# A change to a kernel

A Trainium2 kernel in raw Bass for eight cores. Each change is traced through the code before it is run; then its result is given, and at the end why.

## The inputs

From the reference program:

~~~python
kernel_name = 'mk_prb_d1_jaxref_1024_f3efc2'
def setup_inputs(seed: int = 0):
    np.random.seed(seed)
    _w = jnp.asarray
    def _L0_attn_setup():
        import jax, jax.numpy as jnp
        import numpy as np
        NUM_HEADS = 16
        DIM = 1024
        HARMONICS = 32
        B, L = (2, 2048)
        def holo_linear(x, basis, phase, amp):
            resonance = jnp.einsum('bli,hi->blh', x, basis)
            w = amp * jnp.cos(phase)
            return jnp.einsum('blh,oh->blo', resonance, w)
        key = jax.random.key(seed)
        ks = jax.random.split(key, 13)
        two_pi = 2.0 * np.pi
        def make_proj(k0, k1):
            basis = jax.random.normal(k0, (HARMONICS, DIM), dtype=jnp.float32)
            basis = basis / jnp.linalg.norm(basis, axis=1, keepdims=True)
            phase = jax.random.normal(k1, (DIM, HARMONICS), dtype=jnp.float32) * two_pi
            amp = jnp.ones((DIM, HARMONICS), dtype=jnp.float32) / HARMONICS
            return (basis, phase, amp)
        x = jax.random.normal(ks[0], (B, L, DIM), dtype=jnp.float32)
        bq, pq, aq = make_proj(ks[1], ks[2])
        bk, pk, ak = make_proj(ks[3], ks[4])
        bv, pv, av = make_proj(ks[5], ks[6])
        bo, po, ao = make_proj(ks[7], ks[8])
        return {'x': x, 'basis_q': bq, 'phase_q': pq, 'amp_q': aq, 'basis_k': bk, 'phase_k': pk, 'amp_k': ak, 'basis_v': bv, 'phase_v': pv, 'amp_v': av, 'basis_o': bo, 'phase_o': po, 'amp_o': ao}
    _L0_attn_in = _L0_attn_setup()
    def _L0_ffn_setup():
        import jax, jax.numpy as jnp
        import numpy as np
        B, S, D = (1, 2048, 1024)
        E, K, F = (8, 2, 1408)
        NS = 2
        SCALE = 2.5
        def _swiglu_mlp(x, wg, wu, wd):
            return jax.nn.silu(x @ wg) * (x @ wu) @ wd
        key = jax.random.key(seed)
        ks = jax.random.split(key, 8)
        s = 0.02
        return {'hidden_states': jax.random.normal(ks[0], (B, S, D), jnp.float32), 'gate_w': jax.random.normal(ks[1], (E, D), jnp.float32) * s, 'w_gate': jax.random.normal(ks[2], (E, D, F), jnp.float32) * s, 'w_up': jax.random.normal(ks[3], (E, D, F), jnp.float32) * s, 'w_down': jax.random.normal(ks[4], (E, F, D), jnp.float32) * s, 'sw_gate': jax.random.normal(ks[5], (D, F * NS), jnp.float32) * s, 'sw_up': jax.random.normal(ks[6], (D, F * NS), jnp.float32) * s, 'sw_down': jax.random.normal(ks[7], (F * NS, D), jnp.float32) * s}
    _L0_ffn_in = _L0_ffn_setup()
    _d = {
        "L0_attn_x": _L0_attn_in["x"],
        "L0_attn_basis_q": _L0_attn_in["basis_q"],
        "L0_attn_phase_q": _L0_attn_in["phase_q"],
        "L0_attn_amp_q": _L0_attn_in["amp_q"],
        "L0_attn_basis_k": _L0_attn_in["basis_k"],
        "L0_attn_phase_k": _L0_attn_in["phase_k"],
        "L0_attn_amp_k": _L0_attn_in["amp_k"],
        "L0_attn_basis_v": _L0_attn_in["basis_v"],
        "L0_attn_phase_v": _L0_attn_in["phase_v"],
        "L0_attn_amp_v": _L0_attn_in["amp_v"],
        "L0_attn_basis_o": _L0_attn_in["basis_o"],
        "L0_attn_phase_o": _L0_attn_in["phase_o"],
        "L0_attn_amp_o": _L0_attn_in["amp_o"],
        "L0_ffn_gate_w": _L0_ffn_in["gate_w"],
        "L0_ffn_w_gate": _L0_ffn_in["w_gate"],
        "L0_ffn_w_up": _L0_ffn_in["w_up"],
        "L0_ffn_w_down": _L0_ffn_in["w_down"],
        "L0_ffn_sw_gate": _L0_ffn_in["sw_gate"],
        "L0_ffn_sw_up": _L0_ffn_in["sw_up"],
        "L0_ffn_sw_down": _L0_ffn_in["sw_down"],
    }
    _x0 = _d["L0_attn_x"]
    _d["L0_attn_x"] = jax.random.normal(jax.random.fold_in(jax.random.key(seed), 1), (8, 2048, 1024), dtype=_x0.dtype)
    del _x0
    return _d
~~~

## The kernel

This version passes the check below. Parts that the changes do not touch are left out, as marked.

~~~python
import numpy as np
from contextlib import ExitStack
import concourse.bass as bass
import concourse.mybir as mybir
from concourse.bass_utils import run_bass_kernel_spmd
F32 = mybir.dt.float32
BF16 = mybir.dt.bfloat16
I32 = mybir.dt.int32
U32 = mybir.dt.uint32
AF = mybir.ActivationFunctionType
ALU = mybir.AluOpType
AX = mybir.AxisListType.X
T = 2048
D = 1024
NC8 = 8
NT = 16
NTG = 4
HARM = 32
E = 8
FE = 1408
NFM = 11
# ... lines 22 to 28 left out
MAIN_T = 8
OV = 4
# ... lines 31 to 36 stand in the diff
PX_STEP = 24
OH_STEP = 40
def tiles_of(u):
    return MAIN_T if u < E else OV_T
def tile0(u):
    return u * MAIN_T if u < E else E * MAIN_T + (u - E) * OV_T
# ... lines 43 to 48 left out
    for k, it in enumerate(items):
        into[first + (k * (last - first)) // n].append(it)
def fill_plan():
    plan = [[] for _ in range(NSTEP + 1)]
    def gu(half):
# ... lines 54 to 58 left out
    def down(tg):
# ... lines 60 to 81 left out
        self.at = {}
# ... lines 83 to 89 left out
    def up(self, *event):
        self.n += 1
        if event:
            self.marks.at[(self.name,) + event] = self.n
        return self.n
def build_once(M):
# ... lines 96 to 101 left out
    amp = {p: nc.dram_tensor(f"amp_{p}", [D, HARM], F32, kind="ExternalInput")
           for p in "qkvo"}
    gate_w_h = nc.dram_tensor("gate_w", [E, D], F32, kind="ExternalInput")
    w_gate_h = nc.dram_tensor("w_gate", [E, D, FE], F32, kind="ExternalInput")
    w_up_h = nc.dram_tensor("w_up", [E, D, FE], F32, kind="ExternalInput")
    w_down_h = nc.dram_tensor("w_down", [E, FE, D], F32, kind="ExternalInput")
# ... lines 108 to 115 stand in the diff
    K0 = 204800
    ident_bf = at("ident_bf", [128, 128], BF16, K0)
    ident_f = at("ident_f", [128, 128], F32, K0 + 256)
    wTo = at("wTo", [128, D], BF16, K0 + 768)
    Cpad = at("Cpad", [128, 4 * 128], BF16, K0 + 2816)
    rv = at("rv", [128, NT * HARM], BF16, K0 + 3840)
# ... lines 122 to 139 stand in the diff
    Pt = [at(f"Pt{b}", [128, 1024], BF16, 176128 + 2048 * b) for b in range(4)]
    resO = at("resO", [128, T], BF16, 184320)
# ... lines 142 to 184 left out
    Q2 = Q1 + 64 * len(c16)
    i16 = [at(f"i16_{k}", [128, 16], I32, Q2 + 64 * k) for k in range(2)]
# ... lines 187 to 193 stand in the diff
    V32 = {n: at("v_" + n, [128, OV * E], F32, Q5 + 128 * k) for k, n in enumerate(v32)}
    Q6 = Q5 + 128 * len(v32)
    v4 = ("any", "ev", "mv", "t")
    V4 = {n: at("v4_" + n, [128, OV], F32, Q6 + 32 * k) for k, n in enumerate(v4)}
# ... lines 198 to 205 stand in the diff
    tq2 = at("tq2", [128, NTILE], F32, Q7 + 1184)
    iotaT = at("iotaT", [128, NTILE], F32, Q7 + 1504)
    Q8 = Q7 + 1824
    mb = at("mb", [128, 128], BF16, Q8)
    low = at("low", [128, 128], BF16, Q8 + 256)
    ones128 = at("ones128", [128, 128], BF16, Q8 + 512)
# ... lines 212 to 228 stand in the diff
    q_lg = s0.enter_context(nc.psum_tensor("q_lg", [128, 512], F32))
    q_rq = s0.enter_context(nc.psum_tensor("q_rq", [128, 512], F32))
# ... lines 231 to 242 left out
    dn_bank = (p_dn, p_gu[2], p_gu[1], p_gu[0], p_dn, p_gu[2], p_dn, p_gu[2])
# ... lines 244 to 247 left out
    before = {}
    held = [None, None]
    for s, it in flat:
        b = bank_of(it)
        before[it] = held[b]
# ... lines 253 to 261 left out
    with ExitStack() as st_sem:
        def sem(name):
            return st_sem.enter_context(nc.semaphore(name))
        pe_done = sem("pe_done")
        vec_done = sem("vec_done")
        act_done = sem("act_done")
        pool_done = sem("pool_done")
        phases_in = sem("phases_in")
        basis_in = sem("basis_in")
        x_in = [sem(f"x_in{b}") for b in range(4)]
        xn_sent = [sem(f"xn_sent{b}") for b in range(2)]
        gu_in = [sem(f"gu_in{b}") for b in range(3)]
        dw_in = sem("dw_in")
# ... lines 275 to 283 stand in the diff
                    e.wait_ge(act_done, M["act", "hi", i - 4])
                    e.wait_ge(pool_done, M["pool", "xf", i - 4])
                e.dma_start(x_t[i % 4][:, :], x_h[i * 128:(i + 1) * 128, :]
                            ).then_inc(x_in[i % 4], 16)
                if i >= 3:
                    j = i - 3
                    e.wait_ge(act_done, M["act", "hi", j])
                    e.dma_start(xn_h[j * 128:(j + 1) * 128, :], hi_t[j % 2][:, :]
                                ).then_inc(xn_sent[j % 2], 16)
            for j in range(NT - 3, NT):
# ... lines 294 to 299 stand in the diff
                b = i % 2
                e.wait_ge(vec_done, M["vec", "evac", ("D", i, 1, 2)])
                e.dma_start(out_h[i * 128:(i + 1) * 128, :], xo[b][:, :]
                            ).then_inc(out_sent[b], 16)
                if i + 2 < NT:
# ... lines 305 to 320 stand in the diff
            for k, p in enumerate("qkvo"):
# ... lines 322 to 331 left out
            for i in range(NT):
                b = i % 2
                g.wait_ge(vec_done, M["vec", "stat", i])
                if i >= 2:
                    g.wait_ge(pool_done, M["pool", "lo", i - 2])
                C.up("xf", i)
                g.tensor_scalar(xf_t[b][:, :], x_t[i % 4][:, :], rs_t[b][:, :], nm_t[b][:, :],
                                ALU.mult, ALU.add).then_inc(pool_done, 1)
                g.wait_ge(pool_done, C.n)
# ... lines 341 to 344 left out
                g.tensor_tensor(lo_t[b][:, :], xf_t[b][:, :], hi_t[b][:, :], ALU.subtract
                                ).then_inc(pool_done, 1)
# ... lines 347 to 350 left out
            for name, tile, pat, mult, first in (
                    ("idxB", v3(R_["idxB"]), [[0, 16], [1, 8]], 0, int(BIG)),
# ... lines 353 to 364 stand in the diff
                     [[0, OV], [128, OV_T]], 0, 0)):
                C.up("route_consts")
                g.iota(tile, pat, base=first, channel_multiplier=mult,
                       allow_small_or_imprecise_dtypes=True).then_inc(pool_done, 1)
            for k in range(3, 2 * NGRP):
                kk = k - 3
                half, c = kk // NGRP, (kk % NGRP) * 2 + 1
                g.wait_ge(pe_done, M["pe", "item", ("U", c, 2 * half + 1)])
                load_group(k)
                if k == 8:
                    g.wait_ge(vec_done, M["vec", "tables"])
                    g.wait_ge(pe_done, M["pe", "item", ("OH", NT - 1)])
                    for q in range(2):
                        g.dma_start(
                            Dw[:, q * 11 * D:(q + 1) * 11 * D].rearrange("p (c d) -> p c d", c=11),
                            sw_down_h[q * FE:(q + 1) * FE, :].rearrange("(c p) d -> p c d", p=128)
                        ).then_inc(dw_in, 16)
            def load_gu(u):
                b = u % 2
                if u < E:
                    for w, h in ((wG, w_gate_h), (wU, w_up_h)):
# ... lines 386 to 446 stand in the diff
                for t in range(tiles_of(u)):
# ... lines 448 to 459 stand in the diff
                if C.n:
                    v.wait_ge(vec_done, C.n)
            v.wait_ge(pool_done, M["pool", "iota2d"])
# ... lines 463 to 468 left out
            C.up()
# ... lines 470 to 475 stand in the diff
            v.memset(Cpad[:], 0.0).then_inc(vec_done, 1)
# ... lines 477 to 650 left out
            def routing():
# ... lines 652 to 775 left out
                v.tensor_single_scalar(E8["ov"][:], E8["n"][:], 1024.0, ALU.is_gt
                                       ).then_inc(vec_done, 1)
# ... lines 778 to 782 left out
                v.tensor_tensor(E8["ov"][:], E8["ov"][:], E8["t"][:], ALU.add).then_inc(vec_done, 1)
# ... lines 784 to 789 left out
                    v.tensor_tensor(E8["vo"][:, e_:e_ + 1], E8["vo"][:, e_ - 1:e_],
                                    E8["ov"][:, e_ - 1:e_], ALU.add).then_inc(vec_done, 1)
                own()
                C.up()
                v.tensor_scalar(E8["bo"][:], E8["vo"][:], float(OV_T), float(E * MAIN_T - MAIN_T),
                                ALU.mult, ALU.add).then_inc(vec_done, 1)
# ... lines 796 to 805 left out
                    v.tensor_tensor(v3(wk), v3(mk), e3(E8["e8"]), ALU.mult).then_inc(vec_done, 1)
# ... lines 807 to 811 left out
                    v.tensor_tensor(v3(wk), v3(mk), e3(E8["bo"]), ALU.mult).then_inc(vec_done, 1)
# ... lines 813 to 845 left out
                for i in range(NT):
                    for k in range(2):
                        b_, s_, w_ = ("b1", "s1", "w1") if k == 0 else ("b2", "s2", "w2")
                        o = (2 * i + k) % 4
                        if i >= 2:
                            v.wait_ge(pe_done, M["pe", "item", ("OH", i - 2)])
# ... lines 852 to 858 left out
                        for q, val in enumerate(vals):
                            C.up("onehot", i)
                            v.tensor_scalar(V[o][:, q * NTILE:(q + 1) * NTILE],
                                            R_["iotaR"][:, 0:NTILE], c[s_][:, i:i + 1], val,
                                            ALU.is_equal, ALU.mult).then_inc(vec_done, 1)
                    if i:
                        v.wait_ge(pe_done, M["pe", "item", ("OH", i - 1)])
# ... lines 866 to 873 left out
                v.wait_ge(pe_done, M["pe", "item", ("OH", NT - 1)])
# ... lines 875 to 884 left out
                v.tensor_single_scalar(tq[:], accT[:, N:2 * N], 0.5, ALU.is_lt).then_inc(vec_done, 1)
# ... lines 886 to 895 left out
                v.scalar_tensor_tensor(tq2[:], tq[:], SKIP, tf[:], ALU.mult, ALU.add
# ... lines 897 to 904 stand in the diff
                own()
                C.up()
                v.tensor_single_scalar(tq2[:], accT[:, N:2 * N], 0.5, ALU.is_lt
# ... lines 908 to 915 left out
                v.tensor_tensor(tf[:], tf[:], tq[:], ALU.add).then_inc(vec_done, 1)
# ... lines 917 to 938 left out
                vv = {n: V32[n].ap().rearrange("p (v e) -> p v e", e=8) for n in V32}
                def over_v(t_):
                    return bass.AP(t_, 0, [[8, 128], [0, OV], [1, 8]])
# ... lines 942 to 947 left out
                v.tensor_single_scalar(V32["ind"][:], V32["u"][:], 0.0, ALU.is_ge
                                       ).then_inc(vec_done, 1)
                C.up()
                v.tensor_tensor(vv["t"], vv["u"], over_v(E8["ov"]), ALU.is_lt).then_inc(vec_done, 1)
                own()
                C.up()
                v.tensor_tensor(V32["ind"][:], V32["ind"][:], V32["t"][:], ALU.mult
                                ).then_inc(vec_done, 1)
                own()
# ... lines 957 to 963 stand in the diff
                C.up()
                v.tensor_scalar(V32["u"][:], V32["u"][:], -512.0, -1024.0, ALU.mult, ALU.add
# ... lines 966 to 969 left out
                v.tensor_tensor(vv["u"], vv["u"], over_v(E8["n"]), ALU.add).then_inc(vec_done, 1)
# ... lines 971 to 980 left out
                v.tensor_reduce(V4["mv"][:], vv["u"], AX, ALU.add).then_inc(vec_done, 1)
# ... lines 982 to 995 left out
                v.tensor_scalar(tq[:], tq[:], 511.0, 1.0, ALU.mult, ALU.add).then_inc(vec_done, 1)
                own()
                C.up()
                v.tensor_copy(ntil[:], tq[:]).then_inc(vec_done, 1)
                yield
                C.up()
                v.tensor_scalar(V4["any"][:], V4["any"][:], -SKIP, SKIP, ALU.mult, ALU.add
                                ).then_inc(vec_done, 1)
                own()
# ... lines 1005 to 1027 stand in the diff
                v.wait_ge(pe_done, M["pe", "item", it])
                if it[0] == "G":
# ... lines 1030 to 1033 left out
                    v.scalar_tensor_tensor(silu_t[:], tanh_t[:], 1.0, p_f[0][:, :], ALU.add,
                                           ALU.mult).then_inc(vec_done, 1)
                elif it[0] == "U":
                    _, c, tg = it
                    own()
                    if c == 0 and tg < 2:
                        for b in range(2):
                            v.wait_ge(xn_sent[b], 16 * NT // 2)
                        v.wait_ge(pool_done, M["pool", "lo", NT - 1])
                        v.wait_ge(act_done, M["act", "xnT", NT - 1])
                    if c == 0 and tg >= 2:
                        v.wait_ge(pe_done, M["pe", "item", ("D", (tg - 2) * 4 + 3, 1, 2)])
                    C.up("evac", it)
                    v.scalar_tensor_tensor(hS[tg % 2][:, c * 512:(c + 1) * 512], silu_t[:], 0.5,
                                           p_f[1][:, :], ALU.mult, ALU.mult).then_inc(vec_done, 1)
# ... lines 1049 to 1060 left out
            def head_group(q):
                gq = q % 4
                v.wait_ge(pe_done, M["pe", "pv", q * 16 + 15])
                if gq == 0 and q:
                    v.wait_ge(pe_done, M["pe", "item", ("R", q // 4 - 1)])
# ... lines 1066 to 1069 left out
                v.tensor_copy(U[:, gq * 512:(gq + 1) * 512], p_pv[:, :]).then_inc(vec_done, 1)
# ... lines 1071 to 1075 left out
                v.tensor_tensor(U[:, gq * 512:(gq + 1) * 512], U[:, gq * 512:(gq + 1) * 512],
                                sum_t[:], ALU.mult).then_inc(vec_done, 1)
# ... lines 1078 to 1088 left out
            for u in range(NUNIT):
                for blk in range(blocks_of(u)):
                    for cf in range(NFM):
                        k = blk * NFM + cf
                        v.wait_ge(act_done, M["act", "silu", u, k])
# ... lines 1094 to 1099 stand in the diff
                                        sg[k % 2][:, :], p_gu[k % 3][1], ALU.mult
                                        ).then_inc(vec_done, 1)
# ... lines 1102 to 1113 stand in the diff
            def own():
                if C.n:
                    s.wait_ge(act_done, C.n)
# ... lines 1117 to 1123 left out
            def transposed(i):
# ... lines 1125 to 1134 left out
                s.activation(loT[b][:, :], q_lo[:, :], AF.Copy).then_inc(act_done, 1)
                if i % 4 == 3:
                    tg = i // 4
                    s.wait_ge(pe_done, M["pe", "rq", tg])
# ... lines 1139 to 1153 left out
            s.wait_ge(vec_done, M["vec", "const"])
# ... lines 1155 to 1179 left out
            for st in range(NSTEP):
                for pr in range(2):
                    k = 2 * st + pr
                    s.wait_ge(pe_done, M["pe", "sc", k])
# ... lines 1184 to 1188 left out
                    if pr == 0:
                        for it in plan[st]:
                            if it[0] == "G":
                                _, c, tg = it
                                s.wait_ge(pe_done, M["pe", "item", it])
# ... lines 1194 to 1201 left out
            for u in range(NUNIT):
                for blk in range(blocks_of(u)):
                    for cf in range(NFM):
# ... lines 1205 to 1208 left out
                        elif u:
                            s.wait_ge(vec_done, M["vec", "h", u - 1,
                                                  blocks_of(u - 1) * NFM - 1])
# ... lines 1212 to 1233 stand in the diff
                         p_dn[t % 2].bitcast(BF16).rearrange(
                             "p (c t) -> p c t", c=NC8), AF.Copy).then_inc(act_done, 1)
        def tensor(t):
            C = Count(M, "pe")
            t.wait_ge(vec_done, M["vec", "const"])
# ... lines 1239 to 1254 left out
            def logits(i):
# ... lines 1256 to 1269 left out
                if i % 4 == 3:
                    tg = i // 4
                    if tg:
                        t.wait_ge(act_done, M["act", "rq", tg - 1])
# ... lines 1274 to 1355 left out
            def item(it):
                if before[it] is not None and not (it[0] == "D" and it[3]):
                    t.wait_ge(vec_done, M["vec", "evac", before[it]])
                if it[0] in ("G", "U"):
                    kind, c, tg = it
# ... lines 1361 to 1388 left out
                else:
# ... lines 1390 to 1399 left out
                    if part == 2:
                        t.wait_ge(vec_done, M["vec", "evac", ("R", tg)])
# ... lines 1402 to 1440 left out
            for it in plan[NSTEP]:
                item(it)
            M.at["pe", "merged"] = C.n
            one = t.alloc_register("one")
            t.reg_mov(one, 1)
            ncol = t.alloc_register("ncol")
# ... lines 1447 to 1457 stand in the diff
                        t.wait_ge(act_done, M["act", "y", last])
                    elif u == 1:
                        t.wait_ge(act_done, M["act", "xT", tile0(0) + tiles_of(0) - 2 + tt])
                    else:
                        for k in fill_end:
                            t.wait_ge(vec_done, M["vec", "evac", k])
                for c in range(NC8):
# ... lines 1465 to 1471 stand in the diff
            for tt in range(tiles_of(0)):
                transposes(tile0(0) + tt, 0, tt)
            for u in range(NUNIT):
                b = u % 2
                for blk in range(blocks_of(u)):
# ... lines 1477 to 1479 left out
                    for cf in range(NFM):
                        k = blk * NFM + cf
                        pb = p_gu[k % 3]
                        if k == 0:
                            t.wait_ge(wgu_in[b], 32 * (u // 2 + 1))
                            t.wait_ge(act_done, M["act", "xT", tile0(u) + tiles_of(u) - 1])
# ... lines 1486 to 1493 stand in the diff
                                mm = t.matmul(
                                    pb[m].shape_from_register(sh_blk),
                                    w[b][:, c * FE + cf * 128: c * FE + cf * 128 + 128],
                                    xTu(u)[:, x0:x0 + 512].shape_from_register(sh_blk),
# ... lines 1498 to 1508 stand in the diff
                    t.move_shape([sh_til], [[(one, ncol), (one, one), (one, one), (one, one)]])
                    blk = tt // 4
                    if tt % 4 == 0:
                        t.wait_ge(vec_done, M["vec", "h", u, blk * NFM + NFM - 1])
                    if tt == 0:
                        if u + 1 < NUNIT:
                            t.wait_ge(act_done, M["act", "xT",
                                                  tile0(u + 1) + tiles_of(u + 1) - 1])
                    for d in range(2):
                        if tt >= 4:
                            prev = a - 4 if tt < 6 else a - 2
                            t.wait_ge(vec_done, M["vec", "y", prev]) if d == 0 else \
                                t.wait_ge(act_done, M["act", "y", prev])
                        elif d == 0 and tt:
                            t.wait_ge(vec_done, M["vec", "h", u, blocks_of(u) * NFM - 1])
                        for c in range(NFM):
# ... lines 1525 to 1531 stand in the diff
                        mm.then_inc(pe_done, 1)
                M.at["pe", "down", u] = C.n
# ... lines 1534 to 1572 left out
~~~

## The check

Each version is built for the chip and then run in the instruction-level simulator with its race detector on. The run must end, and the outputs must be finite and agree with the reference within bounds. A version can fail by a data race, a semaphore race, a deadlock, NaN or inf, wrong values, a read of memory that it has not written, or a refusal by the build. The simulator fills memory that was never written with NaN and refuses most reads of bytes that still belong to an earlier tile. The race detector takes semaphore waits and drains, with what follows from them, as order. Queue order serves between TensorE's matmuls and transposes, except in the row-tile case below; on another engine it does not order a compute instruction's write after an earlier compute instruction's read, whatever the distance. It also counts as data races, when nothing orders them, two engines on one PSUM bank and 32-partition quadrant, reads included; two matmuls from different row tiles of one tiling mode into one bank and quadrant; and two Pool instructions in which different Q7 cores both read or both write the same 16 partitions, the cores being counted from each operand's start partition. A wait on an engine's compute instruction covers its earlier compute instructions. Most reads of SBUF or PSUM bytes last written under another tensor's name are refused, padding included.

## Change 1, to the kernel above

~~~diff
--- before.py
+++ after.py
@@ -31,6 +31,8 @@
 OV_T = 4
 NTILE = E * MAIN_T + OV * OV_T
 NUNIT = E + OV
+XN = 8
+YN = 4
 SKIP = 1048576.0
 NSTEP = 256
 NGRP = 11
@@ -108,8 +110,9 @@
     sw_gate_h = nc.dram_tensor("sw_gate", [D, 2 * FE], F32, kind="ExternalInput")
     sw_up_h = nc.dram_tensor("sw_up", [D, 2 * FE], F32, kind="ExternalInput")
     sw_down_h = nc.dram_tensor("sw_down", [2 * FE, D], F32, kind="ExternalInput")
-    out_h = nc.dram_tensor("out", [T + 128, D], F32, kind="ExternalOutput")
+    out_h = nc.dram_tensor("out", [T + MAIN_T * 128, D], F32, kind="ExternalOutput")
     xn_h = nc.dram_tensor("xn", [T, D], BF16, kind="Internal")
+    kept = [nc.dram_tensor(f"kept_{n}", [OV * 128, NC8 * FE], BF16, kind="Internal") for n in "gud"]
     base = (nc.sbuf_base + 31) // 32 * 32
     def at(name, shape, dtype, offset):
         return nc.alloc_sbuf_tensor_at(name, shape, dtype, offset=base + offset)
@@ -122,18 +125,19 @@
     ones32 = at("ones32", [128, 32], BF16, K0 + 4864)
     bias = at("bias", [128, 1], F32, K0 + 4928)
     lg_all = at("lg_all", [128, 128], F32, K0 + 4960)
+    zeros = at("zeros", [128, 352], BF16, K0 + 7072)
     idxG = at("idxG", [128, NTILE], I32, K0 + 5472)
     idxS = at("idxS", [128, NTILE], I32, K0 + 5792)
     wsl = at("wsl", [128, NTILE], F32, K0 + 6112)
     idxWG = at("idxWG", [128, OV], I32, K0 + 6432)
-    idxWD = at("idxWD", [128, OV * NFM], I32, K0 + 6464)
+    idxO = at("idxO", [128, E], I32, K0 + 6464)
     nblk = at("nblk", [128, 2 * E + OV], I32, K0 + 6656)
     ntil = at("ntil", [128, NTILE], I32, K0 + 6752)
     xnT = at("xnT", [128, NC8 * T], BF16, 0)
     gring = [at(f"gring{b}", [128, 2 * NC8 * 256], BF16, 32768 + 8192 * b) for b in range(3)]
     rk4 = at("rk4", [128, T], BF16, 57344)
-    rq = at("rq", [HARM, T], BF16, 61440)
-    U = at("U", [128, 4 * 512], BF16, 65536)
+    rq = at("rq", [HARM, T], BF16, 65536)
+    U = at("U", [128, 4 * 512], BF16, 61440)
     A = [at(f"A{qb}", [128, 4 * 512], BF16, 69632 + 4096 * qb) for qb in range(NTG)]
     hS = [at(f"hS{b}", [128, NFS * 512], BF16, 86016 + 22528 * b) for b in range(2)]
     Dw = at("Dw", [128, NFS * D], BF16, 131072)
@@ -187,7 +191,7 @@
     Q3 = Q2 + 128
     wbf = [at(f"wbf{k}", [128, 16], BF16, Q3 + 32 * k) for k in range(6)]
     Q4 = Q3 + 192
-    e8 = ("n", "ov", "vo", "bo", "t", "e", "e8")
+    e8 = ("n", "ov", "vo", "bo", "t", "e8")
     E8 = {n: at("e_" + n, [128, 8], F32, Q4 + 32 * k) for k, n in enumerate(e8)}
     Q5 = Q4 + 32 * len(e8)
     v32 = ("ind", "t", "u", "vi")
@@ -198,8 +202,6 @@
     Q7 = Q6 + 32 * len(v4)
     iotaP = at("iotaP", [128, 1], F32, Q7)
     lop1 = at("lop1", [128, 1], F32, Q7 + 32)
-    iotaC = at("iotaC", [128, OV * NFM], F32, Q7 + 64)
-    wd_f = at("wd_f", [128, OV * NFM], F32, Q7 + 256)
     nf = at("nf", [128, 2 * E + OV], F32, Q7 + 448)
     tf = at("tf", [128, NTILE], F32, Q7 + 544)
     tq = at("tq", [128, NTILE], F32, Q7 + 864)
@@ -212,17 +214,16 @@
     OHb = [at(f"OHb{k}", [128, 128], BF16, Q8 + 768 + 256 * k) for k in range(4)]
     V = [at(f"V{k}", [128, 5 * NTILE], BF16, Q8 + 1792 + 800 * k) for k in range(4)]
     accT = at("accT", [128, 5 * NTILE], F32, Q8 + 4992)
-    wG = [at(f"wG{b}", [128, NC8 * FE], BF16, 67584 * b) for b in range(2)]
-    wU = [at(f"wU{b}", [128, NC8 * FE], BF16, 67584 * b + 22528) for b in range(2)]
-    wD = [at(f"wD{b}", [128, NFM * D], BF16, 67584 * b + 45056) for b in range(2)]
-    xT0 = at("xT0", [128, NC8 * 1024], BF16, 69632)
-    xT1 = [at(f"xT1{b}", [128, NC8 * 1024], BF16, 135168 + 16384 * b) for b in range(2)]
-    hT = at("hT", [128, NFM * 1024], BF16, 167936)
-    xg = [at(f"xg{b}", [128, D], BF16, 190464 + 2048 * b) for b in range(2)]
-    y = [at(f"y{b}", [128, D], F32, 194560 + 4096 * b) for b in range(2)]
-    sg = [at(f"sg{b}", [128, 512], BF16, 202752 + 1024 * b) for b in range(2)]
+    wG = [at(f"wG{b}", [128, NC8 * FE], BF16, 81920 * b) for b in range(2)]
+    wU = [at(f"wU{b}", [128, NC8 * FE], BF16, 81920 * b + 22528) for b in range(2)]
+    y = [at(f"y{b}", [128, D], F32, 45056 + 4096 * b) for b in range(YN)]
+    sg = [at(f"sg{b}", [128, 512], BF16, 61440 + 1024 * b) for b in range(2)]
+    xg = at("xg", [128, XN * D], BF16, 65536)
+    wD = at("wD", [128, NFM * D], BF16, 126976)
+    xT = [at(f"xT{b}", [128, NC8 * 1024], BF16, 149504 + 16384 * b) for b in range(2)]
+    hT = at("hT", [128, NFM * 1024], BF16, 182272)
     def xTu(u):
-        return xT0 if u == 0 else xT1[u % 2]
+        return xT[u % 2]
     s0 = ExitStack()
     q_hi = [s0.enter_context(nc.psum_tensor(f"q_hi{b}", [128, 1024], BF16)) for b in range(2)]
     q_lo = s0.enter_context(nc.psum_tensor("q_lo", [128, 1024], BF16))
@@ -275,9 +276,12 @@
         xo_in = [sem(f"xo_in{b}") for b in range(2)]
         out_sent = [sem(f"out_sent{b}") for b in range(2)]
         wgu_in = [sem(f"wgu_in{b}") for b in range(2)]
-        wd_in = [sem(f"wd_in{b}") for b in range(2)]
-        xg_in = [sem(f"xg_in{b}") for b in range(2)]
-        y_sent = [sem(f"y_sent{b}") for b in range(2)]
+        wd_in = sem("wd_in")
+        gu_kept = [sem(f"gu_kept{b}") for b in range(2)]
+        d_kept = sem("d_kept")
+        kept_clear = sem("kept_clear")
+        xg_in = [sem(f"xg_in{b}") for b in range(XN)]
+        y_sent = [sem(f"y_sent{b}") for b in range(YN)]
         def sync(e):
             for i in range(NT):
                 if i >= 4:
@@ -294,6 +298,12 @@
                 e.wait_ge(act_done, M["act", "hi", j])
                 e.dma_start(xn_h[j * 128:(j + 1) * 128, :], hi_t[j % 2][:, :]
                             ).then_inc(xn_sent[j % 2], 16)
+            e.wait_ge(vec_done, M["vec", "const"])
+            for h in kept:
+                for q in range(OV):
+                    e.dma_start(h[q * 128:(q + 1) * 128, :].rearrange("p (c j) -> p c j", j=352),
+                                bass.AP(zeros, 0, [[352, 128], [0, NC8 * FE // 352], [1, 352]])
+                                ).then_inc(kept_clear, 16)
             for i in range(2):
                 e.dma_start(xo[i][:, :], x_h[i * 128:(i + 1) * 128, :]).then_inc(xo_in[i], 16)
             for i in range(NT):
@@ -305,16 +315,14 @@
                     e.wait_ge(out_sent[b], 16 * (i // 2 + 1))
                     e.dma_start(xo[b][:, :], x_h[(i + 2) * 128:(i + 3) * 128, :]
                                 ).then_inc(xo_in[b], 16)
-            for b in range(2):
-                e.wait_ge(y_sent[b], 16 * NTILE // 2)
+            for b in range(YN):
+                e.wait_ge(y_sent[b], 16 * NTILE // YN)
         def gpsimd(g):
             C = Count(M, "pool")
             last_row = g.alloc_register("last_row")
             g.reg_mov(last_row, T - 1)
-            last_gu = g.alloc_register("last_gu")
-            g.reg_mov(last_gu, E * 128 - 1)
-            last_d = g.alloc_register("last_d")
-            g.reg_mov(last_d, E * FE - 1)
+            last_kept = g.alloc_register("last_kept")
+            g.reg_mov(last_kept, OV * 128 - 1)
             C.up("iota2d")
             g.iota(iota2d[:, :], [[1, 128]], channel_multiplier=-1,
                    allow_small_or_imprecise_dtypes=True).then_inc(pool_done, 1)
@@ -353,12 +361,9 @@
                     ("iotaR", R_["iotaR"][:, :], [[1, 128]], 0, 0),
                     ("iotaP", iotaP[:, :], [[0, 1]], 1, 0),
                     ("lop1", lop1[:, :], [[0, 1]], 1, 1),
-                    ("e", E8["e"][:, :], [[1, 8]], 0, 0),
                     ("e8", E8["e8"][:, :], [[MAIN_T, 8]], 0, 0),
                     ("vi", V32["vi"].ap().rearrange("p (v e) -> p v e", e=8), [[1, OV], [0, 8]],
                      0, 0),
-                    ("iotaC", iotaC.ap().rearrange("p (v c) -> p v c", c=NFM),
-                     [[0, OV], [128, NFM]], 1, 0),
                     ("iotaT", iotaT[:, 0:E * MAIN_T].rearrange("p (e t) -> p e t", t=MAIN_T),
                      [[0, E], [128, MAIN_T]], 0, 0),
                     ("iotaT2", iotaT[:, E * MAIN_T:NTILE].rearrange("p (e t) -> p e t", t=OV_T),
@@ -386,61 +391,75 @@
                         g.dma_start(w[b][:, :], h[u].rearrange("(p c) f -> p (c f)", c=NC8)
                                     ).then_inc(wgu_in[b], 16)
                 else:
-                    for w, h in ((wG, w_gate_h), (wU, w_up_h)):
+                    for w, h in ((wG, kept[0]), (wU, kept[1])):
                         g.indirect_dma_start(
-                            w[b][:, :], None,
-                            h.ap().rearrange("e (p c) f -> (e p) (c f)", c=NC8),
+                            w[b][:, :], None, h[:, :],
                             bass.IndirectOffsetOnAxis(ap=idxWG[:, u - E:u - E + 1].bitcast(U32),
                                                       axis=0),
-                            bounds_check=last_gu, oob_is_err=False).then_inc(wgu_in[b], 16)
+                            bounds_check=last_kept, oob_is_err=False).then_inc(wgu_in[b], 16)
             def load_d(u):
+                if u < E:
+                    g.dma_start(wD[:, :].rearrange("p (c d) -> p c d", c=NFM),
+                                w_down_h[u].rearrange("(c p) d -> p c d", p=128)
+                                ).then_inc(wd_in, 16)
+                else:
+                    g.indirect_dma_start(
+                        wD[:, :], None, kept[2][:, :],
+                        bass.IndirectOffsetOnAxis(ap=idxWG[:, u - E:u - E + 1].bitcast(U32),
+                                                  axis=0),
+                        bounds_check=last_kept, oob_is_err=False).then_inc(wd_in, 16)
+            def keep(u):
                 b = u % 2
-                if u < E:
-                    g.dma_start(wD[b][:, :].rearrange("p (c d) -> p c d", c=NFM),
-                                w_down_h[u].rearrange("(c p) d -> p c d", p=128)
-                                ).then_inc(wd_in[b], 16)
-                else:
-                    for c in range(NFM):
-                        k = (u - E) * NFM + c
-                        g.indirect_dma_start(
-                            wD[b][:, c * D:(c + 1) * D], None,
-                            w_down_h.ap().rearrange("e f d -> (e f) d"),
-                            bass.IndirectOffsetOnAxis(ap=idxWD[:, k:k + 1].bitcast(U32), axis=0),
-                            bounds_check=last_d, oob_is_err=False).then_inc(wd_in[b], 16)
-            def gather(a):
-                if a >= 2:
-                    g.wait_ge(pe_done, M["pe", "xT", a - 2])
-                g.indirect_dma_start(
-                    xg[a % 2][:, :], None, xn_h[:, :],
-                    bass.IndirectOffsetOnAxis(ap=idxG[:, a:a + 1].bitcast(U32), axis=0),
-                    bounds_check=last_row, oob_is_err=False).then_inc(xg_in[a % 2], 16)
+                where = bass.IndirectOffsetOnAxis(ap=idxO[:, u:u + 1].bitcast(U32), axis=0)
+                g.wait_ge(wgu_in[b], 32 * (u // 2 + 1))
+                g.wait_ge(kept_clear, 16 * 3 * OV)
+                for w, h in ((wG, kept[0]), (wU, kept[1])):
+                    g.indirect_dma_start(h[:, :], where, w[b][:, :], None,
+                                         bounds_check=last_kept, oob_is_err=False
+                                         ).then_inc(gu_kept[b], 16)
+                g.wait_ge(wd_in, 16 * (u + 1))
+                g.indirect_dma_start(kept[2][:, :], where, wD[:, :], None,
+                                     bounds_check=last_kept, oob_is_err=False).then_inc(d_kept, 16)
+            def gathers(u):
+                for t in range(tiles_of(u)):
+                    a = tile0(u) + t
+                    if a >= XN:
+                        g.wait_ge(pe_done, M["pe", "xT", a - XN])
+                    g.indirect_dma_start(
+                        xg[:, (a % XN) * D:(a % XN + 1) * D], None, xn_h[:, :],
+                        bass.IndirectOffsetOnAxis(ap=idxG[:, a:a + 1].bitcast(U32), axis=0),
+                        bounds_check=last_row, oob_is_err=False).then_inc(xg_in[a % XN], 16)
+            g.wait_ge(pe_done, M["pe", "sc", 2 * 191 + 1])
+            C.up("xg_clear")
+            g.memset(xg[:, :], 0.0).then_inc(pool_done, 1)
+            g.wait_ge(pool_done, M["pool", "xg_clear"])
+            g.wait_ge(xn_sent[0], 16 * NT // 2)
+            g.wait_ge(xn_sent[1], 16 * NT // 2)
+            gathers(0)
             g.wait_ge(pe_done, M["pe", "item", ("U", NFS - 1, 3)])
             load_gu(0)
-            g.wait_ge(vec_done, M["vec", "U", 15])
-            g.wait_ge(pe_done, M["pe", "item", ("R", 3)])
-            for b in range(2):
-                C.up("xg_clear", b)
-                g.memset(xg[b][:, :], 0.0).then_inc(pool_done, 1)
-            load_d(0)
-            g.wait_ge(pool_done, M["pool", "xg_clear", 1])
-            g.wait_ge(xn_sent[0], 16 * NT // 2)
-            g.wait_ge(xn_sent[1], 16 * NT // 2)
-            for t in range(tiles_of(0)):
-                gather(tile0(0) + t)
+            gathers(1)
+            g.wait_ge(pe_done, M["pe", "merged"])
             for u in range(NUNIT):
+                if u:
+                    g.wait_ge(pe_done, M["pe", "down", u - 1])
+                    if u < E + 1:
+                        g.wait_ge(d_kept, 16 * u)
+                load_d(u)
                 if u + 1 < NUNIT:
-                    if u == 0:
-                        g.wait_ge(pe_done, M["pe", "merged"])
-                    else:
+                    if u:
                         g.wait_ge(pe_done, M["pe", "gu", u - 1])
-                        load_gu(u + 1)
-                        g.wait_ge(pe_done, M["pe", "down", u - 1])
-                    load_d(u + 1)
-                    for t in range(tiles_of(u + 1)):
-                        gather(tile0(u + 1) + t)
-                    if u == 0:
-                        g.wait_ge(pe_done, M["pe", "gu", 0])
-                        load_gu(1)
+                        if u < E + 1:
+                            g.wait_ge(gu_kept[(u - 1) % 2], 32 * ((u - 1) // 2 + 1))
+                    if u == E - 1:
+                        keep(u)
+                        g.wait_ge(gu_kept[0], 32 * E // 2)
+                        g.wait_ge(gu_kept[1], 32 * E // 2)
+                    load_gu(u + 1)
+                if u + 2 < NUNIT:
+                    gathers(u + 2)
+                if u < E - 1:
+                    keep(u)
                 if u == 0:
                     g.wait_ge(out_sent[0], 16 * NT // 2)
                     g.wait_ge(out_sent[1], 16 * NT // 2)
@@ -448,12 +467,13 @@
                     a = tile0(u) + t
                     g.wait_ge(vec_done, M["vec", "y", a])
                     g.wait_ge(act_done, M["act", "y", a])
-                    if a:
-                        g.wait_ge(y_sent[(a - 1) % 2], 16 * ((a - 1) // 2 + 1))
+                    if t == 0 and u:
+                        for b in range(YN):
+                            g.wait_ge(y_sent[b], 16 * tile0(u) // YN)
                     g.indirect_dma_start(
                         out_h[:, :],
                         bass.IndirectOffsetOnAxis(ap=idxS[:, a:a + 1].bitcast(U32), axis=0),
-                        y[a % 2][:, :], None, compute_op=ALU.add).then_inc(y_sent[a % 2], 16)
+                        y[a % YN][:, :], None, compute_op=ALU.add).then_inc(y_sent[a % YN], 16)
         def vector(v):
             C = Count(M, "vec")
             def own():
@@ -470,6 +490,8 @@
             v.memset(ones32[:], 1.0).then_inc(vec_done, 1)
             C.up()
             v.memset(wTo[:], 0.0).then_inc(vec_done, 1)
+            C.up()
+            v.memset(zeros[:], 0.0).then_inc(vec_done, 1)
             C.up()
             v.memset(epsln[:], EPS_LN).then_inc(vec_done, 1)
             C.up("const")
@@ -897,8 +919,8 @@
                                        ).then_inc(vec_done, 1)
                 own()
                 C.up()
-                v.tensor_scalar(tq[:], tq[:], iotaP[:, :], 0.0, ALU.mult, ALU.add
-                                ).then_inc(vec_done, 1)
+                v.scalar_tensor_tensor(tq[:], iotaT[:], iotaP[:, :], tq[:], ALU.add, ALU.mult
+                                       ).then_inc(vec_done, 1)
                 own()
                 C.up()
                 v.tensor_copy(idxG[:], tq2[:]).then_inc(vec_done, 1)
@@ -957,7 +979,7 @@
                 C.up()
                 v.tensor_reduce(V4["any"][:], vv["ind"], AX, ALU.add).then_inc(vec_done, 1)
                 C.up()
-                v.tensor_tensor(vv["t"], vv["ind"], over_v(E8["e"]), ALU.mult).then_inc(vec_done, 1)
+                v.tensor_tensor(vv["t"], vv["ind"], over_v(E8["vo"]), ALU.mult).then_inc(vec_done, 1)
                 own()
                 C.up()
                 v.tensor_reduce(V4["ev"][:], vv["t"], AX, ALU.add).then_inc(vec_done, 1)
@@ -1005,23 +1027,25 @@
                 C.up()
                 v.scalar_tensor_tensor(V4["t"][:], V4["ev"][:], 128.0, V4["any"][:], ALU.mult,
                                        ALU.add).then_inc(vec_done, 1)
-                C.up()
-                v.scalar_tensor_tensor(V4["ev"][:], V4["ev"][:], float(FE), V4["any"][:], ALU.mult,
-                                       ALU.add).then_inc(vec_done, 1)
                 own()
                 C.up()
                 v.tensor_single_scalar(V4["t"][:], V4["t"][:], iotaP[:, :], ALU.add
                                        ).then_inc(vec_done, 1)
                 C.up()
-                v.tensor_tensor(wd_f.ap().rearrange("p (v c) -> p v c", c=NFM),
-                                iotaC.ap().rearrange("p (v c) -> p v c", c=NFM),
-                                bass.AP(V4["ev"], 0, [[OV, 128], [1, OV], [0, NFM]]), ALU.add
+                v.tensor_single_scalar(E8["t"][:], E8["ov"][:], 0.5, ALU.is_lt
+                                       ).then_inc(vec_done, 1)
+                C.up()
+                v.tensor_scalar(E8["bo"][:], E8["vo"][:], 128.0, iotaP[:, :], ALU.mult, ALU.add
                                 ).then_inc(vec_done, 1)
                 own()
                 C.up()
+                v.scalar_tensor_tensor(E8["t"][:], E8["t"][:], SKIP, E8["bo"][:], ALU.mult, ALU.add
+                                       ).then_inc(vec_done, 1)
+                C.up()
                 v.tensor_copy(idxWG[:], V4["t"][:]).then_inc(vec_done, 1)
+                own()
                 C.up("tables")
-                v.tensor_copy(idxWD[:], wd_f[:]).then_inc(vec_done, 1)
+                v.tensor_copy(idxO[:], E8["t"][:]).then_inc(vec_done, 1)
             def evac(it):
                 if it[0] in ("PX", "OH"):
                     return
@@ -1094,6 +1118,9 @@
                         v.wait_ge(pe_done, M["pe", "up", u, k])
                         if k == 0:
                             v.wait_ge(pe_done, M["pe", "down", u - 1] if u else M["pe", "merged"])
+                            if u == 0:
+                                for b in range(2):
+                                    v.wait_ge(out_sent[b], 16 * NT // 2)
                         own()
                         C.up("h", u, k)
                         v.tensor_tensor(hT[:, cf * 1024 + blk * 512: cf * 1024 + blk * 512 + 512],
@@ -1102,12 +1129,10 @@
                 for t in range(tiles_of(u)):
                     a = tile0(u) + t
                     v.wait_ge(pe_done, M["pe", "dn", a, 0])
-                    if a >= 2:
-                        v.wait_ge(y_sent[a % 2], 16 * (a // 2))
-                    else:
-                        v.wait_ge(out_sent[a], 16 * NT // 2)
+                    if a >= YN:
+                        v.wait_ge(y_sent[a % YN], 16 * (a // YN))
                     C.up("y", a)
-                    v.tensor_single_scalar(y[a % 2][:, 0:512], dn_bank[t][0],
+                    v.tensor_single_scalar(y[a % YN][:, 0:512], dn_bank[t][0],
                                            wsl[:, a:a + 1], ALU.mult).then_inc(vec_done, 1)
         def scalar(s):
             C = Count(M, "act")
@@ -1212,22 +1237,20 @@
                         C.up("silu", u, k)
                         s.activation(sg[k % 2][:, :], p_gu[k % 3][0], AF.Silu
                                      ).then_inc(act_done, 1)
-                        if blk == 0 and u + 1 < NUNIT and 2 <= cf and cf - 2 < tiles_of(u + 1):
-                            rows_T(s, C, u + 1, cf - 2)
+                        if blk == 0 and u + 1 < NUNIT and 3 <= cf and cf - 3 < tiles_of(u + 1):
+                            rows_T(s, C, u + 1, cf - 3)
                 for t in range(tiles_of(u)):
                     a = tile0(u) + t
                     s.wait_ge(pe_done, M["pe", "dn", a, 1])
-                    if a >= 2:
-                        s.wait_ge(y_sent[a % 2], 16 * (a // 2))
-                    else:
-                        s.wait_ge(out_sent[a], 16 * NT // 2)
+                    if a >= YN:
+                        s.wait_ge(y_sent[a % YN], 16 * (a // YN))
                     C.up("y", a)
-                    s.activation(y[a % 2][:, 512:1024], dn_bank[t][1], AF.Copy,
+                    s.activation(y[a % YN][:, 512:1024], dn_bank[t][1], AF.Copy,
                                  scale=wsl[:, a:a + 1]).then_inc(act_done, 1)
         def rows_T(s, C, u, t):
             a = tile0(u) + t
             s.wait_ge(pe_done, M["pe", "xT", a])
-            if t == 0 and u >= 3:
+            if t == 0 and u >= 2:
                 s.wait_ge(pe_done, M["pe", "gu", u - 2])
             C.up("xT", a)
             s.activation(xTu(u).ap().rearrange("p (c t) -> p c t", c=NC8)[:, :, t * 128:(t + 1) * 128],
@@ -1447,11 +1470,10 @@
             sh_blk = t.shape_register(0)
             sh_til = t.shape_register(1)
             def transposes(a, u, tt):
-                t.wait_ge(xg_in[a % 2], 16 * (a // 2 + 1))
+                t.wait_ge(xg_in[a % XN], 16 * (a // XN + 1))
                 if tt >= 2:
                     t.wait_ge(act_done, M["act", "xT", a - 2])
                 else:
-                    prev = tile0(u - 1) - tiles_of(u - 2) if u >= 2 else -1
                     if u >= 2:
                         last = tile0(u - 2) + tiles_of(u - 2) - 1
                         t.wait_ge(vec_done, M["vec", "y", last])
@@ -1465,7 +1487,7 @@
                     mm = t.transpose(
                         p_dn[tt % 2].bitcast(BF16)[
                             :, c * 128:(c + 1) * 128],
-                        xg[a % 2][:, :].rearrange("p (j c) -> p c j", c=NC8)[:, c, :],
+                        xg[:, (a % XN) * D:(a % XN + 1) * D].rearrange("p (j c) -> p c j", c=NC8)[:, c, :],
                         ident_bf[:])
                 C.up("xT", a)
                 mm.then_inc(pe_done, 1)
@@ -1486,8 +1508,9 @@
                         if k >= 3:
                             t.wait_ge(vec_done, M["vec", "h", u, k - 3])
                         elif u:
-                            t.wait_ge(vec_done, M["vec", "y", tile0(u - 1) + tiles_of(u - 1) - 1])
-                            t.wait_ge(act_done, M["act", "y", tile0(u - 1) + tiles_of(u - 1) - 1])
+                            a = tile0(u - 1) + (3, 2, 7 if u <= E else 1)[k]
+                            t.wait_ge(vec_done, M["vec", "y", a])
+                            t.wait_ge(act_done, M["act", "y", a])
                         for m, w in enumerate((wG, wU)):
                             for c in range(NC8):
                                 x0 = c * 1024 + blk * 512
@@ -1498,11 +1521,10 @@
                                     start=(c == 0), stop=(c == NC8 - 1))
                             C.up("gate" if m == 0 else "up", u, k)
                             mm.then_inc(pe_done, 1)
-                        if blk == 0 and u + 1 < NUNIT and 2 <= cf and cf - 2 < tiles_of(u + 1):
-                            transposes(tile0(u + 1) + cf - 2, u + 1, cf - 2)
+                        if blk == 0 and u + 1 < NUNIT and 3 <= cf and cf - 3 < tiles_of(u + 1):
+                            transposes(tile0(u + 1) + cf - 3, u + 1, cf - 3)
                 M.at["pe", "gu", u] = C.n
-                t.wait_ge(wd_in[b], 16 * (u // 2 + 1) if u < E
-                          else 16 * (E // 2 + NFM * ((u - E) // 2 + 1)))
+                t.wait_ge(wd_in, 16 * (u + 1))
                 for tt in range(tiles_of(u)):
                     a = tile0(u) + tt
                     t.reg_load(ncol, ntil[0:1, a:a + 1])
@@ -1525,7 +1547,7 @@
                             mm = t.matmul(
                                 dn_bank[tt][d].shape_from_register(sh_til),
                                 hT[:, c * 1024 + tt * 128: c * 1024 + tt * 128 + 128],
-                                wD[b][:, c * D + d * 512: c * D + d * 512 + 512
+                                wD[:, c * D + d * 512: c * D + d * 512 + 512
                                       ].shape_from_register(sh_til),
                                 start=(c == 0), stop=(c == NFM - 1))
                         C.up("dn", a, d)
~~~

### Trace

1. The diff in order.
- Constants `XN = 8`, `YN = 4`. `out_h` grows to T+1024 rows. Three DRAM tensors `kept` are [512, 11264] bf16.
- `zeros` is added at K0+7072. `idxWD` becomes `idxO`. `rq` and `U` swap places. `E8["e"]`, `iotaC` and `wd_f` go.
- The expert-phase map is redrawn: `wD` single, `xg` 8 slots, `y` 4 slots.
- Semaphores: `wd_in` is single; `gu_kept`, `d_kept` and `kept_clear` are new; `xg_in` has 8 and `y_sent` 4.
- sync clears `kept`. Pool gets `keep`, `gathers`, an earlier `xg_clear`, a new loop order, and one scatter wait per unit.
- vector: dummy rows, `vo` in place of `e`, `idxO`, the `hT` wait, the `y` waits.
- scalar and PE: `rows_T`/`transposes` start at cf 3, and the gate waits name single tiles.

2. New map, in bytes. `wG0` 0–22528, `wU0` to 45056, `y` to 61440, `sg` 61440–63488, `xg` 65536–81920, `wG1`/`wU1` 81920–126976, `wD` to 149504, `xT` to 182272, `hT` to 204800 = K0. Nothing overlaps. NTILE = 64+16 = 80, so `ntil` ends at K0+7072, where `zeros` starts; it ends at 212576. Against 224−16 KiB = 212992 that leaves 416 bytes for `base`, whose value is not printed.

3. Is `xg_clear` too early? It covers `rq` (65536–69632) and `A[0..2]` (to 81920). `M["pe", "sc", 2 * 191 + 1]` is the last score of step 191, or 192 = 3·64 steps, so three of the four `A` tiles are spent, and `A[3]` starts at 81920. `U`, alive until ("R", 3), now lies below `xg`. Reads of `rq` are in left-out lines; nothing printed shows one after step 191. Early tiles that might alias 65536 are left out too.

4. Other first writes over old tiles. `load_gu(0)` keeps its addresses and its wait on ("U", NFS-1, 3). `load_d(0)` and `load_gu(1)` overwrite `A[3]`, `hS` and `Dw` after `g.wait_ge(pe_done, M["pe", "merged"])`. `xT` lands on `Dw` and `Pt` after `M["pe", "xT", a]`, later on PE than merged. `sg` over `U` and `y` over `gring`/`rk4` follow gate and down matmuls. `hT` covers what lay up to 204800; its k = 0 write waits for merged, its own engine, and `out_sent` at 128 each, which replaces the removed `y` waits.

5. Gather ring. `gathers(0)` fills slots 0–7 and needs the memset and `xn_sent`, but no `xT`. `gathers(1)`, a = 8..15, waits `xT` 0..7, the transposes PE makes right after merged; of the gathers, those need only `gathers(0)`. `gathers(2)` at u = 0 waits `xT` 8..15, made in unit 0's block 0 at cf 3..10. At u = 7, `gathers(9)` (a = 68..71) waits `xT` 60..63, made in unit 6. No cycle appears. Each `xg_in` has one gather in flight, since a+8 follows the transposes that waited for a.

6. Can weights be overwritten while `keep` reads them? At u = 1 `load_gu(2)` waits `pe gu 0` and `gu_kept[0]` ≥ 32. At u = 7, `gu_kept[0]` ≥ 128 comes first, then `keep(7)`, then both at 128 (`32 * E // 2`), then `load_gu(8)` reads `kept`. At u = 8 `gu_kept[1]` ≥ 128 protects buffer 1. `load_d(u)` waits `d_kept` 16u up to u = 8, so all eight `d` copies precede the first read of `kept[2]`. Even if an indirect write counts as the whole tensor, `keep(u)` finishes before `keep(u+1)` starts through these same waits.

7. Semaphore counts. `load_d(u)` follows `pe down u-1`, which waited `wd_in` at 16u, so 16(u+1) has one meaning. `kept_clear` gets 3·4 DMAs, 192, the number waited for. The Trainium skill warns that two DMAs in flight on one semaphore make intermediate values ambiguous; the pairs on `gu_kept` and `wgu_in` are awaited only at full totals.

8. Clearing AP: 11264/352 = 32 repeats of 352, matching the "p (c j)" view, and NFM·D = 11264 too. `zeros` is set before `const`, which sync awaits. A source may repeat.

9. Indices of the copies. Expert e stores at `vo`·128+p, plus SKIP when `ov` < 0.5; the bound 511 drops the latter. An overflow unit reads `ev`·128+p with `ev` = Σ ind·`vo`, hence its own expert's row, also when an expert overflows twice. Unused units get SKIP and keep old finite weights. `E8["t"]` and `E8["bo"]` are rewritten only after `own()`, combined after another, and `idxO` is the last write under `tables`, which Pool awaits at k == 8.

10. Scatters in flight together: can they hit one row? `DMA` accumulation loses additions on shared bytes, as the Trainium skill states for accumulating DMAs. In one unit each token appears once, and empty slots now get (`iotaT`+`iotaP`)·mask: tile t, lane p gives 128t+p, at most 1023, within the enlarged `out_h`. Across units, t == 0 waits every `y_sent` at 16·`tile0(u)`/4, which is 32 at u = 1 and 256 at u = 8. The addition of T lies in left-out lines. A detector that took each scatter as all of `out_h` would object; that is not shown.

11. `y` ring: tile a ≥ 4 waits `y_sent[a%4]` ≥ 16·(a//4), so one scatter per semaphore is outstanding. In unit 0 Pool reaches its scatters after `keep(0)`, which needs only loads already issued, so tile 4 can proceed. The end value 16·80/4 = 320 matches.

12. PSUM. `dn_bank` puts p_gu[0] under tile 3, p_gu[1] under 2, p_gu[2] under 1, 5, 7. Gate k = 0, 1, 2 waits for tiles 3, 2, and 7, or 1 after a four-tile unit (u > E). Each is the last user of that pair. Tiles 0, 4, 6 on `p_dn` are covered by `transposes` waiting the last y of unit u−2. Down's first tile waits the last `xT` of unit u+1. `rows_T` waits `pe gu u-2` for u ≥ 2, the last reader of `xT[u % 2]`.

13. Weighing. No printed line leads to a fault. The riskiest new access is the set of concurrent accumulating scatters, closed by the `iotaT` term in the dummy rows and the per-unit `y_sent` waits. Remaining doubt lies in left-out aliases of the moved `rq`, the last bytes of `zeros`, and how the detector treats scattered rows. The forecast is a pass.

Verdict before the run: it passes the check (chance of passing: 75 in 100).

### Result

The version passed the check. It also gave the right result on a Trainium2 chip.

## Why change 1 passed

A near version failed with a data race:

~~~text
RaceCondition: Single-core race (core 0)
READ(out) without proper synchronization with prior op WRITE(out) that updates y_sent3 to 16, but this READ only waited on y_sent3 >= 0. Both are SDMA packets (numbered per (queue, engine) ring, over the whole run, in the order their producers registered them): prior is packet #86 on SWDGE queue 0 (qPoolDynamic) engine 15; current is packet #87 on SWDGE queue 0 (qPoolDynamic) engine 15: same ring (engine 15), but no packet from #86 up to (not including) #87 carries DMB, and a bit on the later packet itself orders nothing before it. Remedy: DMB on the earlier packet (or one between them) if the [cut]
[cut]
~~~

From that version to this one (the hunks that bear on the fault; 11 others are left out):

~~~diff
--- before.py
+++ after.py
@@ -111,7 +111,7 @@
     sw_up_h = nc.dram_tensor("sw_up", [D, 2 * FE], F32, kind="ExternalInput")
     sw_down_h = nc.dram_tensor("sw_down", [2 * FE, D], F32, kind="ExternalInput")
-    out_h = nc.dram_tensor("out", [T + 128, D], F32, kind="ExternalOutput")
+    out_h = nc.dram_tensor("out", [T + MAIN_T * 128, D], F32, kind="ExternalOutput")
     xn_h = nc.dram_tensor("xn", [T, D], BF16, kind="Internal")
-    kept = [nc.dram_tensor(f"kept_{n}", [E * 128, NC8 * FE], BF16, kind="Internal") for n in "gud"]
+    kept = [nc.dram_tensor(f"kept_{n}", [OV * 128, NC8 * FE], BF16, kind="Internal") for n in "gud"]
     base = (nc.sbuf_base + 31) // 32 * 32
     def at(name, shape, dtype, offset):
@@ -910,6 +920,6 @@
                 own()
                 C.up()
-                v.tensor_scalar(tq[:], tq[:], iotaP[:, :], 0.0, ALU.mult, ALU.add
-                                ).then_inc(vec_done, 1)
+                v.scalar_tensor_tensor(tq[:], iotaT[:], iotaP[:, :], tq[:], ALU.add, ALU.mult
+                                       ).then_inc(vec_done, 1)
                 own()
                 C.up()
~~~

The easiest place to break was the group of accumulating scatters that Pool now leaves in flight together. Pool itself waits for `y_sent` only under `if t == 0 and u:`, and within a unit the `y` ring puts a tile's scatter only after those four or more tiles earlier, so up to four neighbouring scatters have nothing between them. They are safe only if no two name the same row of `out`.

Real tokens occur once per unit, so the empty slots decide. The near version multiplied the mask by `iotaP[:, :]` alone, so lane p of every tile got the same spare row. Here `v.scalar_tensor_tensor(tq[:], iotaT[:], iotaP[:, :], tq[:], ALU.add, ALU.mult` gives 128t+p, at most 1023, and `T + MAIN_T * 128` provides the rows.

The message fits: the write of `out` that takes `y_sent3` to 16 is tile 3's, and the read that waited only for `y_sent3 >= 0` is likely a later tile of unit 0 accumulating into the same spare row. In the kernel before the change, a wait on the preceding scatter's `y_sent` before every scatter but the first protected those shared rows.

The deciding rule stands in the message and in the Trainium skill's DMA page: an accumulate reads its destination and writes later, one ring alone does not order the later one's read or write after the earlier one's write, and the order that a kernel author has is the wait on the completion semaphore.

The trace in hindsight. The forecast was right, and step 10 decided it: it took the shared rows of concurrent scatters as the risk and closed it with the `iotaT` term and the per-unit `y_sent` waits. Step 11 is incomplete: `keep(0)` needs more than loads already issued, since it also waits for `kept_clear`, which sync's clearing DMAs raise without waiting for Pool's scatters, so its conclusion stands. The recounts hold: 416 bytes left before `base`, 192 for `kept_clear`, 32 and 256 at units 1 and 8, 320 at the end.

The pass settles that the detector does not treat each scatter as touching all of `out_h`, that `zeros` fits, and that no race arose in this run from left-out uses of `rq`. Step 3 rested partly on left-out lines about `rq` and early tiles, and step 10 on the left-out addition of T.

To carry over. When waits between accumulating scatters are thinned out, work out the destination rows of the padding slots as well as the real ones: every scatter left in flight together needs rows of its own, and the output must be large enough to hold them.
